# A change to a kernel

A Trainium2 kernel in Tile for eight cores. Each change is traced through the code before it is run; then its result is given, and at the end why.

## The inputs

From the reference program:

~~~python
kernel_name = 'mk_conv_preact_d2_conv_nhwc768_00b6f5'
~~~

The reference program's inputs, by name, type and shape, before any split over the cores:

~~~text
x: bfloat16 [4, 32, 32, 768]
L0_conv_Wq: bfloat16 [768, 768]
L0_conv_bq: bfloat16 [768]
L0_conv_Wk: bfloat16 [768, 768]
L0_conv_bk: bfloat16 [768]
L0_conv_Wv: bfloat16 [768, 768]
L0_conv_bv: bfloat16 [768]
L0_conv_Wp: bfloat16 [768, 768]
L0_conv_bp: bfloat16 [768]
L0_conv_rel_h: bfloat16 [63, 64]
L0_conv_rel_w: bfloat16 [63, 64]
L1_conv_w_qkv: bfloat16 [2304, 768]
L1_conv_b_qkv: bfloat16 [2304]
L1_conv_w_pool_q: bfloat16 [3, 3, 1, 64]
L1_conv_w_pool_k: bfloat16 [3, 3, 1, 64]
L1_conv_w_pool_v: bfloat16 [3, 3, 1, 64]
L1_conv_g_q: bfloat16 [64]
L1_conv_b_q: bfloat16 [64]
L1_conv_g_k: bfloat16 [64]
L1_conv_b_k: bfloat16 [64]
L1_conv_g_v: bfloat16 [64]
L1_conv_b_v: bfloat16 [64]
L1_conv_rel_pos_h: bfloat16 [127, 64]
L1_conv_rel_pos_w: bfloat16 [127, 64]
L1_conv_w_proj: bfloat16 [768, 768]
L1_conv_b_proj: bfloat16 [768]
~~~

## The kernel

This version passes the check below.

~~~python
import numpy as np
import ml_dtypes
import concourse.tile as tile
from concourse import bass, mybir
from concourse.libnrt import (
    PhysicalAddress,
    TRN2_NUM_CORES_PER_NODE,
    get_dma_mask_from_physical,
    logical_to_physical_core_id,
)
from concourse.kernels.custom_comms.operand import DstId, remote_transfer
BF = mybir.dt.bfloat16
F32 = mybir.dt.float32
ACT = mybir.ActivationFunctionType
ALU = mybir.AluOpType
AX = mybir.AxisListType
POOL = mybir.EngineType.Pool
SP = mybir.EngineType.SP
NODE = TRN2_NUM_CORES_PER_NODE
C = 768
NCT = 6
TOK = 1024
NPAIR = 3
EPS = 1e-5
NEAR = ((0, 1), (0, 1, 2), (1, 2))
SAFE = (1e-20, 1e20)
CHUNKS = ([(0, 512), (512, 256), (768, 128), (896, 128)], [(0, 384), (384, 256), (640, 128), (768, 128), (896, 128)])
BANKS = {"s": 3, "o": 2, "cv": 3}
PIECES = [[3, 3], [3, 3], [3, 3], [6]]
def input_shard_spec():
    b = ("core_a", "core_b")
    return {
        "x": (b, None, None, None),
        "L0_conv_Wq": (None, "hbm"),
        "L0_conv_Wk": (None, "hbm"),
        "L0_conv_Wv": (None, "hbm"),
        "L0_conv_bq": ("hbm",),
        "L0_conv_bk": ("hbm",),
        "L0_conv_bv": ("hbm",),
        "L1_conv_w_proj": ("hbm", None),
        "L1_conv_b_proj": ("hbm",),
    }
def _constants():
    bf = ml_dtypes.bfloat16
    ident = np.eye(128, dtype=np.float32).astype(bf)
    anti = np.zeros((128, 64), np.float32)
    for j in range(63):
        anti[j, 62 - j] = 1.0
    t = np.arange(TOK)
    oh = np.zeros((64, TOK), np.float32)
    oh[t // 32, t] = 1.0
    oh[32 + t % 32, t] = 1.0
    g = np.arange(384) // 24
    gm = (g[:, None] == g[None, :]).astype(np.float32)
    gm = gm.reshape(3, 128, 3, 128).transpose(0, 2, 1, 3)
    gm = np.ascontiguousarray(np.stack([gm[t, s] for s in range(3) for t in NEAR[s]]).transpose(1, 0, 2))
    cen = np.tile(np.eye(64, dtype=np.float32) - 1.0 / 64.0, (2, 1))
    return ident, anti.astype(bf), oh.astype(bf), gm.astype(bf), cen.astype(np.float32)
def _peer(arm, rank):
    log = arm.logical
    pd = logical_to_physical_core_id(log - log % 8 + rank, 0, trn_type="TRN2")
    pa = PhysicalAddress.from_phys(pd)
    return DstId(rid=pa.rid, pnc=pa.pnc), get_dma_mask_from_physical(arm.pa.phys, pd)
def _arrivals(arm):
    phys = [logical_to_physical_core_id(arm.logical + r, 0, trn_type="TRN2") for r in range(8)]
    return sum(bin(get_dma_mask_from_physical(p, phys[0])).count("1") for p in phys)
def kernel(tc, ins, outs):
    nc = tc.nc
    out = outs[0]
    pid = nc.partition_id()
    unsafe = _pass(tc, ins, out, pid % 2, False)
    with tc.If(unsafe > 0):
        _pass(tc, ins, out, pid % 2, True)
def _pass(tc, ins, out, hf, true_max):
    nc = tc.nc
    mm = nc.tensor.matmul
    act = nc.scalar.activation
    vec = nc.vector
    tg = "t" if true_max else "f"
    ident_np, anti_np, oh_np, gm_np, cen_np = _constants()
    with (
        tc.sbuf_pool(name="const", bufs=1) as cp,
        tc.sbuf_pool(name="work", bufs=1) as wp,
        tc.sbuf_pool(name="rot", bufs=2) as rp,
        tc.psum_pool(name="ps", bufs=1) as psp,
    ):
        def bank(tag, shape, dt=F32, name=None):
            return psp.tile(shape, dt, name=name or tag, tag=tag, bufs=BANKS[tag])
        nc.scalar.preload_act_table_set("natural_log_exp_and_others")
        epst = cp.tile([128, 1], F32, name="epst")
        vec.memset(epst[:], EPS)
        xv = ins["x"][:].rearrange("b h w c -> (b h w) c").rearrange("(t p) c -> p t c", p=128)
        xtok = wp.tile([128, 8, C], BF, name="xtok", tag="xn")
        ident = cp.tile([128, 128], BF, name="ident")
        nc.sync.dma_start(out=ident[:], in_=nc.inline_tensor(ident_np, name=tg + "c_ident")[:])
        for i in range(4):
            nc.sync.dma_start(out=xtok[:, 2 * i:2 * i + 2, :], in_=xv[:, 2 * i:2 * i + 2, :])
        gm = cp.tile([128, 7, 128], BF, name="gm")
        nc.sync.dma_start(out=gm[:], in_=nc.inline_tensor(gm_np, name=tg + "c_gm")[:])
        ones = cp.tile([128, 1], BF, name="ones")
        vec.memset(ones[:], 1.0)
        w0 = {}
        for k in ("q", "k", "v"):
            w0[k] = wp.tile([128, NCT, 384], BF, name="w0" + k, tag="w0" + k)
        def load0(k):
            nc.sync.dma_start(out=w0[k][:], in_=ins["L0_conv_W" + k][:].rearrange("(t p) n -> p t n", p=128))
        def small(name, eng, src, cols, pat, **kw):
            raw = cp.tile([128, cols], BF, name=name)
            eng.dma_start(out=raw[:], in_=src.rearrange(pat, **kw))
            return raw
        anti = cp.tile([128, 64], BF, name="anti")
        nc.sync.dma_start(out=anti[:], in_=nc.inline_tensor(anti_np, name=tg + "c_anti")[:])
        def rel_raw(name, eng, src):
            r = cp.tile([63, 2, 64], BF, name=name)
            for j in range(2):
                eng.dma_start(out=r[:, j, :], in_=src[0:63, :])
            return r
        rels = {"h0": rel_raw("relh0", nc.sync, ins["L0_conv_rel_h"][:]), "w0": rel_raw("relw0", nc.sync, ins["L0_conv_rel_w"][:])}
        load0("q")
        bq0 = small("bq0", nc.sync, ins["L0_conv_bq"][:], 3, "(t p) -> p t", p=128)
        bk0 = small("bk0", nc.sync, ins["L0_conv_bk"][:], 3, "(t p) -> p t", p=128)
        load0("k")
        QA = wp.tile([128, 6, TOK], BF, name="QA")
        KA = wp.tile([128, 6, TOK], BF, name="KA")
        oh = nc.inline_tensor(oh_np, name=tg + "c_oh")
        for h in range(2):
            sl = slice(64, 128) if h % 2 == 0 else slice(0, 64)
            nc.sync.dma_start(out=KA[sl, h::2, :], in_=oh[:].unsqueeze(1).to_broadcast([64, 3, TOK]))
        load0("v")
        bv0 = small("bv0", nc.sync, ins["L0_conv_bv"][:], 3, "(t p) -> p t", p=128)
        bp0 = small("bp0", nc.sync, ins["L0_conv_bp"][:], 6, "(t p) -> p t", p=128)
        wp0 = wp.tile([128, 2 * NPAIR, C], BF, name="wp0")
        def load_wp(j):
            src = ins["L0_conv_Wp"][bass.ds(hf * 384, 384) if j == 0 else bass.ds(384 - hf * 384, 384), :]
            nc.sync.dma_start(out=wp0[:, 3 * j:3 * j + 3, :], in_=src.rearrange("(t p) n -> p t n", p=128))
        load_wp(0)
        wq1r = wp.tile([128, 3, 3, C], BF, name="wq1r", tag="A")
        for t in range(3):
            nc.sync.dma_start(
                out=wq1r[:, t],
                in_=ins["L1_conv_w_qkv"][bass.ds(hf * 384 + t * 768, 384), :].rearrange("(a p) c -> p a c", p=128),
            )
        wp1r = wp.tile([128, 3, 2, 384], BF, name="wp1r", tag="B")
        for j, off in enumerate((hf * 384, 384 - hf * 384)):
            nc.sync.dma_start(
                out=wp1r[:, :, j, :],
                in_=ins["L1_conv_w_proj"][:, bass.ds(off, 384)].rearrange("(a p) c -> p a c", p=128),
            )
        load_wp(1)
        rels["h1"] = rel_raw("relh1", nc.gpsimd, ins["L1_conv_rel_pos_h"][:])
        rels["w1"] = rel_raw("relw1", nc.gpsimd, ins["L1_conv_rel_pos_w"][:])
        bp1 = small("bp1", nc.gpsimd, ins["L1_conv_b_proj"][:], 3, "(t p) -> p t", p=128)
        b1 = []
        for t, nm in enumerate("qkv"):
            raw = cp.tile([128, 6], BF, name="b1" + nm)
            for j in range(2):
                nc.gpsimd.dma_start(out=raw[64 * j:64 * j + 64, :],
                                  in_=ins["L1_conv_b_qkv"][bass.ds(hf * 384 + t * 768, 384)].rearrange("(a p) -> p a", p=64))
            b1.append(raw)
        def vec64(name):
            raw = cp.tile([128, 1], BF, name=name)
            for j in range(2):
                nc.gpsimd.dma_start(out=raw[64 * j:64 * j + 64, :], in_=ins[name][:].rearrange("(p o) -> p o", o=1))
            return raw
        gq, gk, gv = (vec64("L1_conv_g_" + k) for k in "qkv")
        lbq, lbk, lbv = (vec64("L1_conv_b_" + k) for k in "qkv")
        cen = cp.tile([128, 64], F32, name="cen")
        nc.gpsimd.dma_start(out=cen[:], in_=nc.inline_tensor(cen_np, name=tg + "c_cen")[:])
        D = cp.tile([128, 3, 3, 128], BF, name="D")
        DS = cp.tile([128, 3, 2, 2, 64], BF, name="DS")
        vec.memset(DS[:], 0.0)
        lo, hi = slice(0, 64), slice(64, 128)
        wcs = []
        for t, k in enumerate("qkv"):
            raw = cp.tile([128, 9], BF, name="wc" + k)
            for j in range(2):
                nc.gpsimd.dma_start(
                    out=raw[64 * j:64 * j + 64, :],
                    in_=ins["L1_conv_w_pool_" + k][:].rearrange("a b o c -> c (a b o)"),
                )
            wcs.append(raw)
        tabs = {}
        for k in ("h0", "w0", "h1", "w1"):
            tabs[k] = cp.tile([128, 160], BF, name="tab" + k)
            vec.memset(tabs[k][:], 0.0)
        V0 = wp.tile([128, 8, 6, 65], BF, name="V0")
        nc.gpsimd.memset(V0[:, :, :, 64:65], 1.0)
        gqf, gkf = (cp.tile([128, 1], F32, name=n) for n in ("gqf", "gkf"))
        def conv_weights():
            nc.gpsimd.tensor_copy(gqf[:], gq[:])
            nc.gpsimd.tensor_copy(gkf[:], gk[:])
            for t in range(3):
                f = wcs[t]
                for dy in range(3):
                    for src, dst, dx in ((lo, lo, 1), (hi, lo, 2), (lo, hi, 0), (hi, hi, 1)):
                        nc.gpsimd.tensor_scalar_mul(D[src, t, dy, dst], cen[src, :], f[src, 3 * dy + dx:3 * dy + dx + 1])
                    for cd, dx in ((0, 2), (1, 0)):
                        src = hi if dy == 1 else lo
                        nc.gpsimd.tensor_scalar_mul(DS[src, t, cd, dy // 2, :], cen[src, :], f[src, 3 * dy + dx:3 * dy + dx + 1])
        flip = [0]
        def evac_bias(o, i, b):
            flip[0] ^= 1
            if flip[0]:
                vec.tensor_scalar(o, i, b, None, ALU.add)
            else:
                act(o, i, ACT.Identity, bias=b, scale=1.0)
        def evac(o, i, on_act=None):
            flip[0] ^= 1
            if flip[0] if on_act is None else not on_act:
                return vec.tensor_copy(o, i)
            return act(o, i, ACT.Copy)
        def build_table(name, raw, base):
            tab = tabs[name]
            ps = bank("cv", [128, 64], F32, "tps")
            behind(mm(ps[:, 0:63], raw[:].rearrange("p a d -> p (a d)"), anti[0:63, 0:63], start=True, stop=True), anchor[0])
            act(tab[0:64, base + 64:base + 127], ps[0:64, 0:63], ACT.Copy, scale=8.0)
            act(tab[64:128, base:base + 63], ps[64:128, 0:63], ACT.Copy, scale=8.0)
            return tab
        def relative(QP, th, tw):
            RH = rp.tile([128, NPAIR, TOK], BF, name="RH", tag="P", bufs=3)
            RW = rp.tile([128, NPAIR, TOK], BF, name="RW", tag="P", bufs=3)
            QV = QP[:].rearrange("p h (a b) -> p h a b", b=32)
            for g0 in range(0, 32, 5):
                n = min(5, 32 - g0)
                ph = bank("s", [128, 5, NPAIR, 32], F32, "relh")
                for i in range(n):
                    s = 31 - (g0 + i)
                    mm(ph[:, i], th[:, s:s + 128], QV[:, :, g0 + i, :], start=True, stop=True)
                evac(RH[:, :, g0 * 32:(g0 + n) * 32].rearrange("p h (a b) -> p a h b", b=32), ph[:, 0:n])
                pw = bank("s", [128, 5, NPAIR, 32], F32, "relw")
                for i in range(n):
                    s = 31 - (g0 + i)
                    mm(pw[:, i], tw[:, s:s + 128], QV[:, :, :, g0 + i], start=True, stop=True)
                evac(RW[:].rearrange("p h (a b) -> p b h a", b=32)[:, g0:g0 + n], pw[:, 0:n])
            nc.sync.dma_start(out=QA[64:96, 0::2, :], in_=RH[64:96])
            nc.sync.dma_start(out=QA[96:128, 0::2, :], in_=RW[96:128])
            nc.sync.dma_start(out=QA[0:32, 1::2, :], in_=RH[0:32])
            nc.sync.dma_start(out=QA[32:64, 1::2, :], in_=RW[32:64])
        def split_pair(eng, dst, src, p, sl):
            eng.tensor_copy(dst[0:64, 2 * p, sl], src[0:64])
            eng.tensor_copy(dst[64:128, 2 * p + 1, sl], src[64:128])
        def inv_sqrt(v):
            act(v, v, ACT.Ln, bias=epst[:], scale=1.0)
            return act(v, v, ACT.Exp, scale=-0.5)
        anchor = [None]
        def split(x, shape, tag):
            sp = rp.tile([128, 2] + shape, BF, name=tag, tag=tag)
            vec.tensor_copy(sp[:, 0], x)
            vec.tensor_tensor(sp[:, 1], x, sp[:, 0], ALU.subtract)
            return [sp[:, 0], sp[:, 1]]
        def over_groups(ps, parts, first=0):
            for s in range(3):
                for i, v in enumerate(parts):
                    for j, t in enumerate(NEAR[s]):
                        k = sum(len(x) for x in NEAR[:s]) + j
                        m = mm(ps[:, s], gm[:, k, :], v[:, t], start=i == 0 and j == 0, stop=i == len(parts) - 1 and j == len(NEAR[s]) - 1)
            return m
        def gn_coeffs(sx, cm, second):
            sq, e, r, ng = (rp.tile([128, NCT], F32, name=n, tag=n) for n in ("gsq", "ge", "gr", "ng"))
            vec.tensor_scalar(ng[:], sx, -cm, None, ALU.mult)
            second(e[:])
            vec.tensor_tensor(sq[:], ng[:], ng[:], ALU.mult)
            vec.tensor_tensor(r[:], e[:], sq[:], ALU.subtract)
            vec.tensor_scalar(r[:], r[:], EPS, None, ALU.max)
            act(r[:], r[:], ACT.Ln)
            act(r[:], r[:], ACT.Exp, scale=-0.5)
            return r, ng
        def normalise(dst, src, r, ng, sl):
            nmr = rp.tile([128, NCT], F32, name="gnmr", tag="gnmr")
            for ct in range(NCT):
                if ct == 1:
                    vec.tensor_tensor(nmr[:], ng[:], r[:], ALU.mult)
                k = ct % 3 * 2 + ct // 3
                if ct % 3 == 2:
                    act(dst[:, ct, sl], src[:, ct, sl], ACT.Identity, bias=nmr[:, k:k + 1], scale=r[:, k:k + 1])
                else:
                    vec.tensor_scalar(dst[:, ct, sl], src[:, ct, sl], ng[:, k:k + 1], r[:, k:k + 1], ALU.add, ALU.mult)
        turned = [None]
        rall = cp.tile([128, 2, 6, 8], F32, name="rall")
        def attention(L, V, fill, finish, keys):
            OT = wp.tile([128, NPAIR * TOK], BF, name=f"OT{L}", tag="OT")
            order = [(c, h) for c in range(len(CHUNKS[L])) for h in range(6)]
            P = {}
            O = {}
            def scores(i):
                c, h = order[i]
                t0, n = CHUNKS[L][c]
                P[i] = rp.tile([128, 8, n], BF, name="P", tag="P", bufs=3)
                if true_max:
                    return [lambda: shifted_scores(P[i], h, t0, n)]
                per = 512 // n
                def block(k0):
                    s = bank("s", [128, per, n], F32, "S")
                    for j in range(per):
                        mm(s[:, j], keys(h, k0 + j), QA[:, h, t0:t0 + n], start=True, stop=True)
                    act(P[i][:, k0:k0 + per, :], s[:], ACT.Exp, scale=0.125)
                return [lambda k0=k0: block(k0) for k0 in range(0, 8, per)]
            def shifted_scores(p, h, t0, n):
                for q0 in range(0, n, 128):
                    s = [bank("s", [128, 4, 128], F32, "S") for _ in range(2)]
                    for kt in range(8):
                        mm(s[kt // 4][:, kt % 4], QA[:, h, t0 + q0:t0 + q0 + 128], keys(h, kt), start=True, stop=True)
                    m = rp.tile([128, 2], F32, name="m", tag="m")
                    for j in range(2):
                        vec.tensor_reduce(m[:, j:j + 1], s[j][:], AX.XY, ALU.max)
                    vec.tensor_tensor(m[:, 0:1], m[:, 0:1], m[:, 1:2], ALU.max)
                    vec.tensor_scalar(m[:, 0:1], m[:, 0:1], -0.125, None, ALU.mult)
                    e = rp.tile([128, 8, 128], BF, name="e", tag="kp")
                    for j in range(2):
                        act(e[:, 4 * j:4 * j + 4, :], s[j][:], ACT.Exp, bias=m[:, 0:1], scale=0.125)
                    pt = bank("cv", [128, 8, 128], BF, "et")
                    for kt in range(8):
                        nc.tensor.transpose(pt[:, kt, :], e[:, kt, :], ident[:])
                    vec.tensor_copy(p[:, :, q0:q0 + 128], pt[:])
            def values(i):
                c, h = order[i]
                t0, n = CHUNKS[L][c]
                nq = n // 128
                if h % 2 == 0:
                    O[c, h // 2] = rp.tile([128, nq, 2, 64], BF, name="O", tag="O", bufs=2)
                o = O[c, h // 2]
                box = []
                def av(qt):
                    if not box:
                        box.append(bank("o", [128, nq, 65], F32, "po"))
                    for kt in range(8):
                        mm(box[0][:, qt], P[i][:, kt, qt * 128:(qt + 1) * 128], V[:, kt, h, :], start=kt == 0, stop=kt == 7)
                def norm():
                    po = box[0]
                    r = rall[:, L, h, t0 // 128:t0 // 128 + nq]
                    vec.reciprocal(r, po[:, :, 64])
                    vec.tensor_tensor(o[:, :, h % 2, :], po[:, :, 0:64], r.unsqueeze(2).to_broadcast([128, nq, 64]), ALU.mult)
                def last():
                    av(nq - 1)
                    norm()
                return [lambda qt=qt: av(qt) for qt in range(nq - 1)] + [last]
            def turn(i):
                c, h = order[i]
                t0, n = CHUNKS[L][c]
                o, p = O[c, h // 2], h // 2
                pt = bank("o" if L == 1 and c == 0 else "cv", [128, n], BF, "pt")
                for qt in range(n // 128):
                    nc.tensor.transpose(pt[:, qt * 128:(qt + 1) * 128], o[:, qt].rearrange("p a d -> p (a d)"), ident[:])
                dst = OT[:, NPAIR * t0 + p * n:NPAIR * t0 + (p + 1) * n]
                if L == 0:
                    turned[0] = vec.tensor_scalar(dst, pt[:], bv0[:, p:p + 1], None, ALU.add)
                else:
                    turned[0] = vec.scalar_tensor_tensor(dst, pt[:], gv[:], QR[:, p, t0:t0 + n], ALU.mult, ALU.add)
            queue = {}
            def merge(i, first, blocks):
                for f in first:
                    f()
                other = queue.pop(i, []) + list(fill.get(i, ()))
                done = 0
                for k, blk in enumerate(blocks):
                    blk()
                    upto = (k + 1) * len(other) // len(blocks)
                    for f in other[done:upto]:
                        f()
                    done = upto
                for f in other[done:]:
                    f()
            def after(i):
                c, h = order[i]
                s = i + 1 if h == 5 else i + 2
                if h % 2 == 1:
                    queue.setdefault(s, []).append(lambda: turn(i))
                if h == 5:
                    for d, fs in finish(OT, c).items():
                        queue.setdefault(s + d, []).extend(fs)
            n = len(order)
            for i in range(n + 1):
                end = i > 0 and order[i - 1][1] == 5
                blocks = scores(i) if i < n and not end else []
                if i > 0 and not end:
                    v = values(i - 1)
                    m = max(1, len(blocks))
                    mixed = []
                    d = 0
                    for k in range(m):
                        if k < len(blocks):
                            mixed.append(blocks[k])
                        u = (k + 1) * len(v) // m
                        mixed += v[d:u]
                        d = u
                    blocks = mixed
                first = []
                if end:
                    after(i - 1)
                    v = values(i - 1)
                    blocks = scores(i) if i < n else []
                    for j, f in enumerate(v):
                        first += blocks[j:j + 1] + [f]
                    blocks = blocks[len(v):]
                merge(i, first, blocks)
                if i > 0 and not end:
                    after(i - 1)
            for i in sorted(queue):
                for f in queue[i]:
                    f()
        def behind(later, earlier):
            tc.add_manual_dep(later.ins, earlier.ins.name,
                              mybir.DependencyInfo(mybir.DependencyClass.NoSync, mybir.DependencyReason.DATA), reason="order")
        def warm(src, n, cols, anchor=None):
            w = bank("cv", [128, 512], F32, "warm")
            for _ in range(n):
                m = mm(w[:, 0:cols], src[:, 0:128], src[:, 0:cols], start=True, stop=True)
                if anchor is not None:
                    behind(m, anchor)
                anchor = m
        xT = wp.tile([128, NCT, TOK], BF, name="xT")
        wsrc = DS[:].rearrange("p t c k d -> p (t c k d)")
        warm(wsrc, 5, 512)
        def turn_x(tt, anchor=None):
            pt = bank("s", [128, NCT, 128], BF, "xt")
            for ct in range(NCT):
                t = nc.tensor.transpose(pt[:, ct], xtok[:, tt, ct * 128:(ct + 1) * 128], ident[:])
                if anchor is not None:
                    behind(t, anchor)
            evac(xT[:, :, tt * 128:(tt + 1) * 128], pt[:], on_act=True)
        gsum = bank("cv", [128, 3, 2, 2, 8], F32, "gsum")
        for g in range(4):
            xs = rp.tile([128, 2, C], BF, name="xs", tag="P", bufs=3)
            for j in range(2):
                tt = 2 * g + j
                vec.tensor_tensor(xs[:, j], xtok[:, tt], xtok[:, tt], ALU.mult)
                if g < 3:
                    turn_x(tt)
                for k, src in enumerate((xtok[:, tt], xs[:, j])):
                    for ct in range(NCT):
                        m = mm(gsum[:, ct % 3, ct // 3, k, tt:tt + 1], src[:, ct * 128:(ct + 1) * 128], ones[:], start=True, stop=True)
        sums = rp.tile([128, 3, 2, 2], F32, name="sums", tag="sums")
        vec.tensor_reduce(sums[:], gsum[:], AX.X, ALU.add)
        for tt in (6, 7):
            turn_x(tt, m)
        gps0 = bank("cv", [128, 3, 2, 2], F32, "gps")
        anchor[0] = over_groups(gps0, split(sums[:], [3, 2, 2], "gsp"))
        gv0 = gps0[:].rearrange("p s a v -> p (s a) v")
        N = 24.0 * TOK
        g0 = gn_coeffs(gv0[:, :, 0], 1.0 / N, lambda e: vec.tensor_scalar(e, gv0[:, :, 1], 1.0 / N, EPS, ALU.mult, ALU.add))
        xn = wp.tile([128, NCT, TOK], BF, name="xn0", tag="xn")
        for c in range(2):
            normalise(xn, xT, *g0, slice(c * 512, (c + 1) * 512))
            if c == 0:
                th0 = build_table("h0", rels["h0"], 0)
                tw0 = build_table("w0", rels["w0"], 32)
                warm(wsrc, 3, 512, anchor[0])
        def project(tag, w, cols, x, c):
            ps = bank(tag, [128, 512], F32, "pj0")
            for ct in range(NCT):
                mm(ps[:], w[:, ct, cols], x[:, ct, c * 512:(c + 1) * 512], start=ct == 0, stop=ct == NCT - 1)
            return ps
        QP0 = wp.tile([128, NPAIR, TOK], BF, name="QP0", tag="QP")
        for c in range(2):
            for p in range(NPAIR):
                sl = slice(c * 512, (c + 1) * 512)
                ps = project("s", w0["q"], slice(p * 128, (p + 1) * 128), xn, c)
                evac_bias(QP0[:, p, sl], ps[:], bq0[:, p:p + 1])
                split_pair(vec, QA, QP0[:, p, sl], p, sl)
        def key0(p, c):
            sl = slice(c * 512, (c + 1) * 512)
            ps = project("cv", w0["k"], slice(p * 128, (p + 1) * 128), xn, c)
            kp = rp.tile([128, 512], BF, name="kp", tag="kp")
            evac_bias(kp[:], ps[:], bk0[:, p:p + 1])
            split_pair(vec, KA, kp[:], p, sl)
        def val0(tt):
            ps = bank("cv", [128, 384], F32, "pv")
            for ct in range(NCT):
                mm(ps[:], xn[:, ct, tt * 128:(tt + 1) * 128], w0["v"][:, ct, :], start=ct == 0, stop=ct == NCT - 1)
            vec.tensor_copy(V0[:, tt, :, 0:64], ps[:].rearrange("p (h d) -> p h d", d=64))
        relative(QP0, th0, tw0)
        for c in range(2):
            key0(0, c)
        for tt in range(4):
            val0(tt)
        def bias_x():
            for ct in range(NCT):
                vec.tensor_scalar(xT[:, ct], xT[:, ct], bp0[:, ct:ct + 1], None, ALU.add)
        wq1T = wp.tile([128, NCT, 1152], BF, name="wq1T")
        wp1T = wp.tile([128, NCT, 384], BF, name="wp1T")
        def tr_wq(t, ct2, on_act, anchor, tag="cv"):
            pt = bank(tag, [128, 2, 384], BF, "wt")
            for j in range(2):
                for a in range(3):
                    m = nc.tensor.transpose(pt[:, j, a * 128:(a + 1) * 128], wq1r[:, t, a, (ct2 + j) * 128:(ct2 + j + 1) * 128], ident[:])
                    if anchor is not None:
                        behind(m, anchor)
            e = evac(wq1T[:, ct2:ct2 + 2, t * 384:(t + 1) * 384], pt[:], on_act=on_act)
            if anchor is not None and not on_act:
                behind(e, turned[0])
            return [m]
        def tr_wp(ct2, on_act):
            pt = bank("cv", [128, 2, 384], BF, "wt2")
            for j in range(2):
                ct = ct2 + j
                for a in range(3):
                    nc.tensor.transpose(pt[:, j, a * 128:(a + 1) * 128],
                                        wp1r[:, a, ct // 3, (ct % 3) * 128:(ct % 3 + 1) * 128], ident[:])
            evac(wp1T[:, ct2:ct2 + 2, :], pt[:], on_act=on_act)
        def wq_steps(t, on_act=False, anchor=None):
            return [lambda ct2=ct2: tr_wq(t, ct2, on_act, anchor) for ct2 in range(0, NCT, 2)]
        tab1 = []
        def tables1():
            tab1.extend((build_table("h1", rels["h1"], 0), build_table("w1", rels["w1"], 32)))
        fill0 = {
            0: [lambda tt=tt: val0(tt) for tt in range(4, 8)],
            1: [lambda c=c: key0(1, c) for c in range(2)],
            2: [lambda c=c: key0(2, c) for c in range(2)],
            3: [conv_weights, bias_x],
            7: wq_steps(0),
            8: [lambda ct2=ct2: tr_wp(ct2, False) for ct2 in range(0, NCT, 2)],
            9: [tables1],
        }
        RCV = wp.tile([128, NCT * TOK - NPAIR * CHUNKS[0][-1][1]], BF, name="RCV")
        RO = wp.tile([128, NPAIR * TOK], BF, name="RO")
        LAST = len(CHUNKS[1]) - 1
        G = [nc.dram_tensor(f"{tg}gather{j}", [8, 128, 384], BF)[:] for j in range(7)]
        GS = wp.tile([128, 8, 384], BF, name="GS")
        G.append(GS[:].rearrange("p r n -> r p n"))
        ok = wp.tile([128, 1], F32, name="ok")
        oks = wp.tile([128, 8, 1], F32, name="oks")
        acc = xT
        st1 = cp.tile([128, NCT, len(CHUNKS[0]) - 1, 6], F32, name="st1")
        with tc.collective(
            replica_groups=[list(range(8))],
            shared_outs=[RCV[:], RO[:], GS[:], oks[:]] + G[:7],
            sems=sum(len(p) for p in PIECES) + len(CHUNKS[1]) + 8 + 1,
        ) as cc:
            sem = iter(cc.sems)
            def send(s, mk):
                for arm in tc.SwitchCoreId([POOL], n=NODE):
                    to, src, dst = mk(arm.logical % 8)
                    did, mask = _peer(arm, to)
                    cc.remote_dma_fused([
                        remote_transfer(dst_ids=[did], dma_engine_mask=mask, remote_sem=s.sem, src=src, dst=dst)
                    ])
            LAST0 = len(CHUNKS[0]) - 1
            fresh = rp.tile([128, 3, 2, 6], F32, name="fresh", tag="fresh")
            prior = rp.tile([128, 3, 2, 6], F32, name="prior", tag="prior")
            vec.memset(prior[:], 0.0)
            def prior_sums():
                mv = rp.tile([128, 3, 2, 2], F32, name="mv", tag="mv")
                for t in range(NCT):
                    vec.bn_aggr(mv[:, t % 3, t // 3], st1[:, t])
                m = CHUNKS[0][LAST0][0]
                sq1 = rp.tile([128, 3, 2], F32, name="sq1", tag="sq1")
                vec.tensor_tensor(sq1[:], mv[:, :, :, 0], mv[:, :, :, 0], ALU.mult)
                vec.tensor_tensor(sq1[:], mv[:, :, :, 1], sq1[:], ALU.add)
                vec.tensor_scalar(prior[:, :, :, 0], sq1[:], float(m), None, ALU.mult)
                vec.tensor_scalar(prior[:, :, :, 1], mv[:, :, :, 0], m / 64.0, None, ALU.mult)
                parts0.extend(split(prior[:], [3, 2, 6], "psp"))
            parts0 = []
            def finish_last(OT, c):
                t0, n = CHUNKS[0][c]
                sl = slice(t0, t0 + n)
                mine, dst = OT[:, NPAIR * t0:NPAIR * (t0 + n)], RCV[:, NCT * t0:NCT * t0 + NPAIR * n]
                s = next(sem)
                pps = {}
                last = [None]
                def chained(m, first=True):
                    if first and last[0] is not None:
                        behind(m, last[0])
                    last[0] = m
                    return m
                def own(ct, ps_range):
                    w = slice(ct * 128, (ct + 1) * 128)
                    if ct not in pps:
                        pps[ct] = bank("s" if ct < 3 else "cv", [128, n], F32, "pp")
                        chained(mm(pps[ct][:], ident[:], acc[:, ct, sl], start=True, stop=False))
                    for p in ps_range:
                        chained(mm(pps[ct][:], wp0[:, p, w], mine[:, p * n:(p + 1) * n], start=False, stop=False))
                def go():
                    send(s, lambda r: (r ^ 1, mine, dst))
                def wt(i, on_act):
                    for m in tr_wq(1 + i // 3, i % 3 * 2, on_act, last[0], "o"):
                        last[0] = m
                def early():
                    for ct in range(NCT):
                        own(ct, (0, 1))
                def all_own():
                    wt(0, True)
                    wt(1, False)
                    for ct in range(NCT):
                        own(ct, (2,))
                    wt(2, True)
                    wt(3, False)
                def arrive():
                    cc.wait_inc(s, 16, acquire=[dst])
                    for ct in range(NCT):
                        w = slice(ct * 128, (ct + 1) * 128)
                        for p in range(NPAIR):
                            chained(mm(pps[ct][:], wp0[:, NPAIR + p, w], dst[:, p * n:(p + 1) * n], start=False, stop=p == NPAIR - 1))
                        vec.bn_stats(fresh[:, ct % 3, ct // 3], pps[ct][:])
                        act(acc[:, ct, sl], pps[ct][:], ACT.Copy)
                    wt(4, True)
                    wt(5, True)
                return {0: [go, all_own], 8: [prior_sums, arrive]}
            def finish0(OT, c):
                t0, n = CHUNKS[0][c]
                if c == LAST0:
                    return finish_last(OT, c)
                sl = slice(t0, t0 + n)
                early, late = [], []
                ct0 = 0
                for k in PIECES[c]:
                    snd = rp.tile([128, k, n], BF, name="snd", tag="snd", bufs=2)
                    dst = RCV[:, NCT * t0 + ct0 * n:NCT * t0 + (ct0 + k) * n]
                    s = next(sem)
                    a = acc[:, ct0:ct0 + k, sl]
                    def part(j, snd=snd, ct0=ct0):
                        ps = bank("cv", [128, n], F32, "pp")
                        for p in range(NPAIR):
                            o = NPAIR * t0 + p * n
                            mm(ps[:], wp0[:, p, (ct0 + j) * 128:(ct0 + j + 1) * 128], OT[:, o:o + n], start=p == 0, stop=p == NPAIR - 1)
                        evac(snd[:, j], ps[:])
                    def go(snd=snd, dst=dst, s=s, a=a):
                        send(s, lambda r: (r ^ 1, snd[:].rearrange("p k n -> p (k n)"), dst))
                        (nc.gpsimd if c >= 2 else vec).tensor_tensor(a, a, snd[:], ALU.add)
                    def recv(k=k, dst=dst, s=s, a=a):
                        cc.wait_inc(s, 16, acquire=[dst])
                        vec.tensor_tensor(a, a, dst.rearrange("p (k n) -> p k n", k=k), ALU.add)
                    def stats(ct):
                        vec.bn_stats(st1[:, ct, c], acc[:, ct, sl])
                    early += [lambda j=j, f=part: f(j) for j in range(k)] + [go]
                    late += [recv] + [lambda ct=ct0 + j, f=stats: f(ct) for j in range(k)]
                    ct0 += k
                plan = {0: early}
                for i, f in enumerate(late):
                    plan.setdefault(3 + (i + 1) // 2, []).append(f)
                return plan
            attention(0, V0, fill0, finish0, lambda h, kt: KA[:, h, kt * 128:(kt + 1) * 128])
            halves = fresh[:].rearrange("p t a (e v) -> p (t a) e v", e=2)
            vec.scalar_tensor_tensor(halves[:, :, :, 0], halves[:, :, :, 1], 64.0, halves[:, :, :, 1], ALU.mult, ALU.mult)
            gps1 = bank("o", [128, 3, 2, 6], F32, "gps")
            anchor[0] = over_groups(gps1, parts0 + split(fresh[:], [3, 2, 6], "fsp"))
            R = rp.tile([128, NCT, 3], F32, name="R", tag="R")
            vec.tensor_reduce(R[:], gps1[:].rearrange("p s a (e v) -> p (s a) v e", e=2), AX.X, ALU.add)
            def second(e):
                vec.scalar_tensor_tensor(e, R[:, :, 0], N * EPS, R[:, :, 2], ALU.add, ALU.add)
                vec.tensor_scalar(e, e, 1.0 / N, None, ALU.mult)
            g1 = gn_coeffs(R[:, :, 1], 64.0 / N, second)
            xn1 = wp.tile([128, NCT, TOK], BF, name="xn1", tag="xn")
            warm(wsrc, 4, 512, anchor[0])
            normalise(xn1, acc, *g1, slice(0, TOK))
            QP1 = wp.tile([128, NPAIR, TOK], BF, name="QP1", tag="QP")
            QR = wp.tile([128, NPAIR, TOK], BF, name="QR", tag="A")
            pads = []
            for tag in ("xa", "w0k", "w0v", "w0q"):
                x = wp.tile([128, 3, 34, 16], BF, name="pad" + tag, tag=tag)
                nc.gpsimd.memset(x[:], 0.0)
                pads.append([x[:, j] for j in range(3)])
            units = [(0, h) for h in range(6)]
            for p in range(NPAIR):
                units += [(1, 2 * p), (1, 2 * p + 1), (2, 2 * p), (2, 2 * p + 1)]
            cvs, yys = {}, {}
            scaled = [None, None]
            def unit_project(u, tag):
                t, h = units[u]
                xa, xc, xd = pads[u % 4]
                ps = bank(tag, [128, 32, 16], F32, "qkv1")
                xe = xn1[:].rearrange("p t (m f) -> p t f m", f=2)
                for ct in range(NCT):
                    for f in range(2):
                        mm(ps[64 * f:64 * f + 64], wq1T[:, ct, t * 384 + h * 64:t * 384 + (h + 1) * 64], xe[:, ct, f],
                           start=ct == 0, stop=ct == NCT - 1)
                evac_bias(xa[:, 1:33, :], ps[:], b1[t][:, h:h + 1])
                nc.gpsimd.tensor_copy(xc[0:64, 1:33, 0:15], xa[0:64, 1:33, 1:16])
                nc.gpsimd.tensor_copy(xd[64:128, 0:32, 1:16], xa[64:128, 1:33, 0:15])
                vec.tensor_copy(xc[64:128, 0:32, 0:15], xa[0:64, 1:33, 1:16])
                vec.tensor_copy(xd[0:64, 1:33, 1:16], xa[64:128, 1:33, 0:15])
            def unit_conv(u):
                t, h = units[u]
                xa, xc, xd = (x.rearrange("p a b -> p (a b)") for x in pads[u % 4])
                pc = bank("cv", [128, 4, 128], F32, "cv")
                for j in range(4):
                    o = 8 * j * 16
                    for dy in range(3):
                        if dy == 2:
                            for cd, x, dst in ((0, xc, pc[:, j, 64:128]), (1, xd, pc[:, j, 0:64])):
                                for k in range(2):
                                    mm(dst, x[:, o + k * 32:o + k * 32 + 128], DS[:, t, cd, k, :], start=False, stop=False)
                        mm(pc[:, j], xa[:, o + dy * 16:o + dy * 16 + 128], D[:, t, dy, :], start=dy == 0, stop=dy == 2)
                sq = rp.tile([128, 8, 64], BF, name="sq", tag="sq")
                y = pc[:].rearrange("p a (f d) -> p (a f) d", d=64)
                act(sq[:], y, ACT.Square, scale=0.125)
                rs = rp.tile([128, 8], F32, name="rs", tag="rs")
                vec.tensor_reduce(rs[:], sq[:], AX.X, ALU.add)
                cvs[u] = y, rs
            def unit_scale(u):
                t, h = units[u]
                y, rs = cvs.pop(u)
                scaled[0] = inv_sqrt(rs[:])
                rb = rs[:].unsqueeze(2).to_broadcast([128, 8, 64])
                if t == 2:
                    scaled[1] = vec.tensor_tensor(V0[:, :, h, 0:64], y, rb, ALU.mult)
                    return
                if h % 2 == 0:
                    yys[t, h // 2] = rp.tile([128, 8, 2, 64], BF, name="yy", tag="yy")
                scaled[1] = vec.tensor_tensor(yys[t, h // 2][:, :, h % 2, :], y, rb, ALU.mult)
            def unit_turn(u):
                t, h = units[u]
                if t == 2 or h % 2 == 0:
                    return
                p = h // 2
                yy = yys.pop((t, p))
                pt = bank("o", [128, TOK], BF, "qt")
                for j in range(8):
                    nc.tensor.transpose(pt[:, j * 128:(j + 1) * 128], yy[:, j].rearrange("p h d -> p (h d)"), ident[:])
                pt = pt[:].rearrange("p (b f m) -> p b m f", b=4, f=2)
                def tok(ap):
                    return ap.rearrange("p (b m f) -> p b m f", b=4, f=2)
                if t == 0:
                    behind(act(tok(QP1[:, p]), pt, ACT.Identity, bias=lbq[:], scale=gqf[:]), scaled[0])
                    split_pair(vec, QA, QP1[:, p], p, slice(0, TOK))
                else:
                    behind(act(tok(KA[0:64, h - 1]), pt[0:64], ACT.Identity, bias=lbk[0:64], scale=gkf[0:64]), scaled[0])
                    behind(vec.tensor_scalar(tok(KA[64:128, h]), pt[64:128], gk[64:128], lbk[64:128], ALU.mult, ALU.add), scaled[1])
            def pair_steps(u, tag):
                fs = []
                more, here = u + 2 < len(units), u < len(units)
                if more:
                    fs.append(lambda: unit_project(u + 2, tag))
                if u:
                    fs.append(lambda: unit_scale(u - 1))
                if more:
                    fs.append(lambda: unit_project(u + 3, tag))
                if here:
                    fs += [lambda: unit_conv(u), lambda: unit_conv(u + 1), lambda: unit_scale(u)]
                if u:
                    fs.append(lambda: unit_turn(u - 1))
                return fs
            unit_project(0, "s")
            unit_project(1, "s")
            for u in range(0, 10, 2):
                for f in pair_steps(u, "s"):
                    f()
                if u == 6:
                    relative(QP1, *tab1)
            xr = wp.tile([128, 3, TOK], BF, name="xr", tag="B")
            def residual():
                for q in range(3):
                    qr = vec.tensor_scalar(QR[:, q], QP1[:, q], lbv[:], None, ALU.add)
                    r = vec.tensor_scalar(xr[:, q], acc[:, bass.ds(hf * 3 + q, 1), :].squeeze(1), bp1[:, q:q + 1], None, ALU.add)
                    behind(r, qr)
            fill1 = {i: pair_steps(10 + 2 * i, "cv") for i in range(5)}
            fill1[0].append(residual)
            ov = out[:].rearrange("b h w c -> b (h w) c")
            bad = cp.tile([1, 1], mybir.dt.int32, name="bad")
            def finish1(OT, c):
                t0, n = CHUNKS[1][c]
                nt = n // 128
                blk = slice(NPAIR * t0, NPAIR * (t0 + n))
                s1 = next(sem)
                s2 = [next(sem) for _ in range(nt)]
                fin = rp.tile([128, nt, 384], BF, name="fin", tag="snd", bufs=2)
                def swap():
                    send(s1, lambda r: (r ^ 1, OT[:, blk], RO[:, blk]))
                def arrive():
                    cc.wait_inc(s1, 16, acquire=[RO[:, blk]])
                def part(j):
                    ps = bank("cv", [128, 384], F32, "fo")
                    ts = t0 + j * 128
                    for p in range(NPAIR):
                        o = NPAIR * t0 + p * n + j * 128
                        mm(ps[:], OT[:, o:o + 128], wp1T[:, p, :], start=p == 0, stop=False)
                    for q in range(3):
                        m = mm(ps[:, q * 128:(q + 1) * 128], xr[:, q, ts:ts + 128], ident[:], start=False, stop=False)
                    if c == LAST:
                        warm(wsrc, 5, 384, m)
                    for p in range(NPAIR):
                        o = NPAIR * t0 + p * n + j * 128
                        mm(ps[:], RO[:, o:o + 128], wp1T[:, 3 + p, :], start=False, stop=p == NPAIR - 1)
                    if c == LAST:
                        evac(fin[:, j, 0:224], ps[:, 0:224], on_act=True)
                        evac(fin[:, j, 224:], ps[:, 224:], on_act=False)
                    else:
                        evac(fin[:, j], ps[:])
                    send(s2[j], lambda r: (0, fin[:, j], G[ts // 128][r]))
                def store(j):
                    ts = t0 + j * 128
                    for arm in tc.SwitchCoreId([POOL, SP], n=NODE):
                        if arm.logical % 8 == 0:
                            cc.wait_inc(s2[j], _arrivals(arm), acquire=[GS[:] if c == LAST else G[ts // 128]])
                            for b in range(4):
                                if c in (LAST - 1, LAST - 2):
                                    for h in range(2):
                                        nc.sync.dma_start(out=ov[b, ts:ts + 128, h * 384:(h + 1) * 384], in_=G[ts // 128][2 * b + h])
                                    continue
                                src = GS[:, 2 * b:2 * b + 2, :] if c == LAST else G[ts // 128][2 * b:2 * b + 2].rearrange("h p n -> p h n")
                                dst = ov[b, ts:ts + 128, :].rearrange("p (h n) -> p h n", h=2)
                                nc.sync.dma_start(out=dst, in_=src)
                def check():
                    rr = rall[:].rearrange("p a b c -> p (a b c)")
                    inr = [rp.tile([128, 96], F32, name=f"inr{j}", bufs=1) for j in range(2)]
                    behind(vec.tensor_scalar(inr[0][:], rr, SAFE[0], None, ALU.is_gt), turned[0])
                    behind(vec.tensor_scalar(inr[1][:], rr, SAFE[1], None, ALU.is_lt), turned[0])
                    vec.tensor_tensor(inr[0][:], inr[0][:], inr[1][:], ALU.mult)
                    vec.tensor_reduce(ok[:], inr[0][:], AX.X, ALU.min)
                    s = next(sem)
                    cc.remote_dma_broadcast_einops(oks[:], ok[:], remote_sem=s, repeat="R p f -> S p R f")
                    def judge():
                        cc.wait_inc(s, 16, acquire=[oks[:]])
                        okb = rp.tile([128, 2], BF, name="okb")
                        vec.memset(okb[:, 1:2], 1.0)
                        vec.tensor_reduce(okb[:, 0:1], oks[:], AX.XY, ALU.min)
                        cnt = bank("cv", [1, 1], F32, "cnt")
                        mm(cnt[:], okb[:, 0:1], okb[:, 1:2], start=True, stop=True)
                        vec.tensor_scalar(bad[:], cnt[:], 127.5, None, ALU.is_lt)
                    judges.append(judge)
                judges = []
                parts = [lambda j=j: part(j) for j in range(nt)]
                if c == LAST:
                    if not true_max:
                        return {0: [swap, check], 1: [arrive] + parts, 2: [lambda: judges[0](), lambda: store(0)]}
                    return {0: [swap], 1: [arrive] + parts, 2: [lambda: store(0)]}
                d = 1 if CHUNKS[1][c + 1][1] > 128 else 2
                plan = {0: [swap], d: [arrive] + parts}
                for j in range(nt):
                    plan.setdefault(2 * d + (j + 1) // 2, []).append(lambda j=j: store(j))
                return plan
            attention(1, V0, fill1, finish1, lambda h, kt: KA[:, h].rearrange("p (b m f) -> p b f m", b=4, f=2)[:, kt // 2, kt % 2])
            return None if true_max else nc.values_load(bad[0:1, 0:1], min_val=0, max_val=1)
~~~

## The check

Each version is built for the chip and then run in the instruction-level simulator with its race detector on. The run must end, and the outputs must be finite and agree with the reference within bounds. A version can fail by a data race, a semaphore race, a deadlock, NaN or inf, wrong values, a read of memory that it has not written, or a refusal by the build. The simulator fills memory that was never written with NaN and refuses most reads of bytes that still belong to an earlier tile. Tile gives a tile its slot at its first write; tiles of one tag take their slots in the order in which the code first writes them, while other ready work may be reordered; a deadlock over slots is found when the kernel is built.

## Change 1, to the kernel above

~~~diff
--- before.py
+++ after.py
@@ -366,7 +366,9 @@
                 if h % 2 == 1:
                     queue.setdefault(s, []).append(lambda: turn(i))
                 if h == 5:
-                    for d, fs in finish(OT, c).items():
+                    plan = finish(OT, c)
+                    queue[s][0:0] = plan.pop(-1, [])
+                    for d, fs in plan.items():
                         queue.setdefault(s + d, []).extend(fs)
             n = len(order)
             for i in range(n + 1):
@@ -594,7 +596,7 @@
                         act(acc[:, ct, sl], pps[ct][:], ACT.Copy)
                     wt(4, True)
                     wt(5, True)
-                return {0: [go, all_own], 8: [prior_sums, arrive]}
+                return {-1: [early], 0: [go, all_own], 8: [prior_sums, arrive]}
             def finish0(OT, c):
                 t0, n = CHUNKS[0][c]
                 if c == LAST0:
~~~

### Trace

1. Hunk 1, in `after`: the dictionary from `finish(OT, c)` is named `plan`; its entry at key -1 is popped and put at the front of `queue[s]`, and the other entries are appended as before. Hunk 2, the last return of `finish_last`: adds `-1: [early]`. `early` touches the "s" and "cv" PSUM tags through `own`, plus `wp0`, `mine`, `acc` and `ident`.

2. Does `queue[s][0:0]` always find a list? Chunk ends have h == 5, which is odd, so `queue.setdefault(s, []).append(lambda: turn(i))` has just run. The key exists. The plans of `finish0` for c = 0, 1, 2 and of `finish1` have no key -1, so `pop(-1, [])` gives an empty list and their order is unchanged. Only c = 3 of layer 0 is affected.

3. Indices for that chunk: CHUNKS[0] has four chunks, so `order` has 24 entries and the last is i = 23, (c=3, h=5). `after(23)` is called in trip 24, where `end` is true, and s = 24. From chunk 2 (i = 17, s = 18) the late list has eight items at offsets 3,4,4,5,5,6,6,7, so `queue[24]` already holds two `stats` calls. After the change it reads: early, two stats, turn(23), go, all_own. Trip 24 runs `values(23)` first (tag "o"), then this list, since `scores` gives no blocks.

4. Does `early` read OT parts already written? It calls `own(ct, (0, 1))`, reading `mine[:, 0:n]` and `mine[:, n:2n]`. Those are written by `turn(19)` at s = 21 and `turn(21)` at s = 23, both earlier in code. `acc` is `xT` with `bias_x` applied in trip 3, and the chunk-3 columns have no other writer before `arrive`. These reads are sound. `all_own` then calls `own(ct, (2,))`, finds `ct in pps`, and adds p = 2 without another `start=True`. As printed before, `early` was defined and never called, so the change adds pairs 0 and 1 to the sum.

5. Which banks does `early` take? `bank("s" if ct < 3 else "cv", [128, n], F32, "pp")`: ct 0, 1, 2 take three "s" tiles and ct 3, 4, 5 take three "cv" tiles. `BANKS = {"s": 3, "o": 2, "cv": 3}`, so both tags are filled. Each tile is next accumulated in `all_own` and last read in `arrive` by `vec.bn_stats(fresh[...], pps[ct][:])` and `act(acc[:, ct, sl], pps[ct][:], ACT.Copy)`. None can be released before that read.

6. Does anything between `early` and `arrive` ask for "s" or "cv"? The `wt` steps pass "o" to `tr_wq`, so they stay clear. The stats calls use no PSUM. `turn(23)` does ask: `pt = bank("o" if L == 1 and c == 0 else "cv", [128, n], BF, "pt")`. Here L = 0, so the tag is "cv". Its first write comes in code after the three "cv" tiles of `early`, so it is the fourth tile on three slots and must wait for one of ct 3, 4, 5 to be released, ct 3 being the oldest.

7. Can ct 3 be released without `turn(23)`? Its accumulation includes `own(3, (2,))`, reading `mine[:, 2*n:3*n]`. For h = 5, p = 2, that is the `dst` that `turn(23)` writes with `vec.tensor_scalar(dst, pt[:], bv0[...])`. So: pt waits for the release of pps[3]; the release waits for the `arrive` read; that read waits for the p = 2 matmul; the matmul waits for OT part 2; OT part 2 waits for pt. The cycle closes on one core.

8. Could reordering break it? Tiles of one tag are first written in code order, so pt cannot take a slot ahead of pps[3..5]. In the old order `turn(23)` came first in `queue[24]`, and `all_own` took the "cv" banks after it; that order kept the ring open. A second path closes the same way: `go` sends the whole of `mine`, part 2 included, and the peer core runs the same program, so `cc.wait_inc(s, 16, acquire=[dst])` cannot be met either.

9. Remaining places. The "s" tiles of ct 0 to 2 follow the last scores of trip 23, whose reads by Exp do not depend on `early`. PSUM rules: each pps tile has its own bank, and its one `start=True` matmul opens the group, as the Trainium skill's PSUM page asks for the first matmul of an accumulation group. No fault there.

10. Weighing: the slot cycle in steps 6 and 7 holds on every schedule and in both passes, and it is met at build time, before any value is computed. The forecast is a deadlock over the "cv" slots.

Verdict before the run: it deadlocks (chance of passing: 3 in 100).

### Result

The version deadlocked.

~~~text
concourse.bass_interp.DeadlockException: Deadlock detected!
Tile pt_2737 (needed by I-2738, InstMatmult from kernel.py::343) is waiting for a slot of tag 'cv' of pool 'ps' (bufs=3); all of that tag's slots are held by pp_2723, pp_2727, pp_2731.
If the tiles on a line above must be live at the same time, raise bufs= for their tag or give some of them another tag.
Core 0, ins I-2739, InstTensorScalarPtr from kernel.py::346 deadlocked waiting for instruction I-2738, InstMatmult from kernel.py::343 to complete in instruction I-2739
Core 0, ins I-2740, BassTileSwitchBlock from kernel.py::533 deadlocked waiting for instruction I-2739, InstTensorScalarPtr from kernel.py::346 to complete in instruction I-2740
Core 0, ins I-2884, InstTensorCopy from kernel.py::210 deadlocked waiting for instruction I-2739, InstTensorScalarPtr from kernel.py::346 to start in instruction I-2884
Core 0, ins I-2885, InstMatmult from kernel.py::573 deadlocked waiting for instruction I-2739, InstTensorScalarPtr from kernel.py::346 to complete in instruction I-2885
Core 0, ins I-2886, InstMatmult from kernel.py::573 deadlocked waiting for instruction I-2739, InstTensorScalarPtr from kernel.py::346 to complete in instruction I-2886
Core 0, ins I-2886, InstMatmult from kernel.py::573 deadlocked waiting for instruction I-2885, InstMatmult from kernel.py::573 to start in instruction I-2886
Core 0, ins I-2887, InstMatmult from kernel.py::573 deadlocked waiting for instruction I-2886, InstMatmult from kernel.py::573 to start in instruction I-2887
Core 0, ins I-2888, InstMatmult from kernels/kernel
~~~

## Trying a fix

Steps 6 and 7 found this fault. The message's `pt_2737` is the tile of `turn(23)`, and `pp_2723`, `pp_2727`, `pp_2731` are `pps[3]` to `pps[5]`. That one turn needs a slot outside "cv"; "o" is free once `norm` of `values(23)` has read.

~~~diff
--- before.py
+++ after.py
@@ -339,5 +339,5 @@
                 t0, n = CHUNKS[L][c]
                 o, p = O[c, h // 2], h // 2
-                pt = bank("o" if L == 1 and c == 0 else "cv", [128, n], BF, "pt")
+                pt = bank("o" if (L == 1 and c == 0) or (L == 0 and i == len(order) - 1) else "cv", [128, n], BF, "pt")
                 for qt in range(n // 128):
                     nc.tensor.transpose(pt[:, qt * 128:(qt + 1) * 128], o[:, qt].rearrange("p a d -> p (a d)"), ident[:])
~~~

`turn(23)` now takes one of the two "o" slots after the `po` tiles, whose last reads need nothing from `early`, and before the `wt` tiles. It is released by its own `vec.tensor_scalar`, so the ring opens. No other "cv" or "s" tile is first written between `early` and `arrive`, and the bank total stays 8. The remaining risk is a second fault hidden so far, in ordering or in values; it looks small. Chance of passing: 90 in 100.

The patched version passed the check.

The run confirms that moving this `pt` to "o" ends the deadlock and hides no second fault the check sees; it was not run on a chip. It cures the fault for the check and keeps `early` in front. It gives up some freedom on "o": the `wt` tiles now share its two slots with `pt` as well.

## Why change 1 failed

The deciding rule, stated with the check, is that tiles of one tag get their first writes in code order, so `pt` cannot overtake the accumulators. Before the change, `turn(23)` stood ahead of `all_own`: its tile was written and read before `own` opened any "cv" accumulator. With `early` in front, the last taker of "cv" produces what the three holders still need.

On a chip. The build stops while the instructions are being ordered, so no program exists and nothing reaches a chip.

The trace in hindsight. The forecast was right, and steps 5 to 7 decided it.

Step 8 is false in "`turn(23)` came first in `queue[24]`". Two `stats` calls from chunk 2 stood ahead of it, as step 3 itself lists. The true fact is that `turn(23)` was the first taker of a "cv" bank there and preceded `all_own`. The conclusion is untouched.

The further path in step 8, through the peer's send, was not shown by the run, whose message names no peer. The claim "in both passes" in step 10 was not run separately. The patched version keeps `early` and passes, which bears out for the check the reads of step 4.

To carry over. When a step that opens long-lived PSUM accumulators is moved earlier, count the slots of their tag and list every tile of that tag first written before they are released. If the accumulators hold every slot of the tag, and one of those tiles produces an operand that they all still need, the slots close a cycle.
